# A change to a kernel

A Trainium2 kernel in raw Bass. Each change is traced through the code before it is run; then its result is given, and at the end why.

## The inputs

From the reference program:

~~~python
kernel_name = 'mk_adaln_ffn_d1_seqx_r2_f14d94'
~~~

The reference program's inputs, by name, type and shape:

~~~text
x: float32 [4, 1024, 1024]
fside_BxSxS_0: float32 [4, 1024, 1024]
cond_512: float32 [4, 256]
L0_cond_w: float32 [1024]
L0_cond_u: float32 [1024]
L0_ffn_W1: float32 [4096, 1024]
L0_ffn_W2: float32 [1024, 4096]
~~~

## The kernel

This version passes the check below. Lines that stand in the diff are not repeated here, as marked.

~~~python
from contextlib import ExitStack
import concourse.bass as bass
from concourse import mybir
P = 128
ALU = mybir.AluOpType
ACT = mybir.ActivationFunctionType
F16 = mybir.dt.float16
F32 = mybir.dt.float32
I16 = mybir.dt.int16
I32 = mybir.dt.int32
AX_X = mybir.AxisListType.X
CLIP = 30.0
EXP_CLIP = 10686474581524.463
DEN_MIN = 1e-8
QSTEP = 0.1
OUT_SCALE = 64.0
ACT_SCALE = 16.0
FREE = 1
V_LIMIT = 1000.0
def adaln_ffn_kernel(nc, x, fside, cond, w, u, w1, w2, out):
    B, HALVES, CT, _, T = x.shape
    TD = cond.shape[1]
    STEPS = w1.shape[0]
    DT = w2.shape[0]
    FT = w2.shape[2]
    FPS = FT // STEPS
    BLOCKS = B * HALVES
    ITER = STEPS // 2
    CHUNK = FPS * CT * P
    PIECE = CHUNK // ITER
    assert DT == STEPS == CT and HALVES == 2 and FPS == 4 and CHUNK == FT * P
    with ExitStack() as ctx:
        def sb(name, shape, dt):
            return ctx.enter_context(nc.sbuf_tensor(name, shape, dt))
        def sem(name):
            return ctx.enter_context(nc.semaphore(name))
        w1_half = nc.dram_tensor("w1_half", [STEPS, P, CHUNK], F16).ap()
        w2_half = nc.dram_tensor("w2_half", [DT, P, CHUNK], F16).ap()
        w1_full = w1.rearrange("s p j c m -> s p (j c m)")
        w2_full = w2.rearrange("s p f m -> s p (f m)")
        w_ring = sb("w_ring", [P, 4, CHUNK], F16)
        act = sb("act", [P, FT, 2, T], F16)
        mix = sb("mix", [P, 2, CT, 2, T], F16)
        w1_ring = w_ring[:, 0:2, :].rearrange("p s (j c m) -> p s j c m", j=FPS, c=CT)
        w2_ring = w_ring[:, 2:4, :].rearrange("p s (f m) -> p s f m", f=FT)
        w_gen = w_ring[:, :, :].bitcast(F32).rearrange("p (s a) n -> p s (a n)", s=2)
        w1_gen = w_gen.rearrange("p s (j c m) -> p s j c m", j=FPS, c=CT)
# ... lines 48 to 63 stand in the diff
        xy = sb("xy", [P, 2, T], F32)
        chk_full = sb("chk_full", [P, PIECE], F32)
        chk_half = sb("chk_half", [P, PIECE], F16)
        w_sb = sb("w_sb", [P, CT], F32)
        u_sb = sb("u_sb", [P, CT], F32)
        cond_sb = sb("cond_sb", [P, B, TD], F32)
        tsum = sb("tsum", [P, B], F32)
        tf = sb("tf", [P, B], F32)
# ... lines 72 to 93 stand in the diff
        s_ekp = sem("s_ekp")
        s_ekvp = sem("s_ekvp")
        s_denp = sem("s_denp")
        s_nump = sem("s_nump")
        s_ek = sem("s_ek")
# ... lines 99 to 104 stand in the diff
        s_nbwd = sem("s_nbwd")
        s_dbwd = sem("s_dbwd")
        s_carry = sem("s_carry")
        s_num1 = sem("s_num1")
        s_den1 = sem("s_den1")
# ... lines 110 to 115 stand in the diff
        s_mixhi = sem("s_mixhi")
        s_mix = sem("s_mix")
        s_w1 = [sem(f"s_w1_{k}") for k in range(2)]
# ... lines 119 to 125 stand in the diff
        s_y = sem("s_y")
        s_x = [sem(f"s_x{k}") for k in range(2)]
        s_res = [sem(f"s_res{k}") for k in range(2)]
        s_store = [sem(f"s_store{k}") for k in range(2)]
        s_chkload = sem("s_chkload")
        s_chk = sem("s_chk")
        s_vote = sem("s_vote")
        s_votes = sem("s_votes")
        s_flag = sem("s_flag")
        def begin_free(eng, sems):
            for x in sems:
# ... lines 137 to 146 stand in the diff
            begin_free(sp, s_store)
            sp.dma_start(w_sb[:], w).then_inc(s_const, 16)
            sp.dma_start(u_sb[:], u).then_inc(s_const, 16)
            sp.dma_start(cond_sb[:, :, :].rearrange("p b t -> p (b t)"),
                         cond.rearrange("(o b) t -> o (b t)", o=1).to_broadcast([P, B * TD])).then_inc(s_const, 16)
# ... lines 152 to 172 stand in the diff
            def residual(n, b, slot, i, k):
                sp.wait_ge(s_store[k], FREE + 16 * (ITER * n + i))
                sp.dma_start(xy[:, k, :], x[b, 1 - slot, 2 * i + k]).then_inc(s_x[k], 16)
            def store(n, b, slot, i, k):
                sp.wait_ge(s_res[k], FREE + ITER * n + i + 1)
                sp.dma_start(out[b, 1 - slot, 2 * i + k], xy[:, k, :]).then_inc(s_store[k], 16)
            def ffn_block(n, b, next_b, slot):
                for i in range(ITER):
                    if next_b is not None:
                        load_tile(CT * (n + 1) + i, CT * next_b + i, next_b, slot == 1, i)
                    if i == 0:
                        for k in range(2):
                            residual(n, b, slot, 0, k)
                    for k in range(2):
                        s = 2 * i + k
                        if not (next_b is None and i == ITER - 1):
                            sp.wait_ge(s_h, FREE + FT * n + FPS * (s + 1))
                            sp.dma_start(w_ring[:, k, :], w1_half[(s + 2) % STEPS]).then_inc(s_w1[k], 16)
                        if k == 0:
                            load_check(n, 0, i)
                for i in range(ITER):
                    if next_b is not None:
                        c = ITER + i
                        load_tile(CT * (n + 1) + c, CT * next_b + c, next_b, slot == 1, c)
                    for k in range(2):
                        d = 2 * i + k
                        if not (next_b is None and i == ITER - 1):
                            sp.wait_ge(s_y, DT * n + d + 1)
                            sp.dma_start(w_ring[:, 2 + k, :], w2_half[(d + 2) % DT]).then_inc(s_w2[k], 16)
                        if k == 0:
                            load_check(n, 1, i)
                        store(n, b, slot, i, k)
                        if i + 1 < ITER:
                            residual(n, b, slot, i + 1, k)
            each_block(sp, ffn_block, 0)
            for k in range(2):
                sp.wait_ge(s_store[k], FREE + 16 * ITER * BLOCKS)
            def general_block(n, b, next_b, slot):
                for c in range(CT):
                    load_tile(CT * n + c, CT * (B + b) + c, b, slot == 0, c)
                for k in range(2):
                    residual(n, b, slot, 0, k)
                for t in range(STEPS + DT):
                    k = t % 2
                    m = n - BLOCKS
                    if t < 2:
                        sp.wait_ge(s_y, DT * n)
                    elif t < STEPS + 2:
                        sp.wait_ge(s_h, FREE + FT * n + FPS * (t - 1))
                    else:
                        sp.wait_ge(s_y, DT * n + (t - STEPS - 1))
                    src = w1_full[t] if t < STEPS else w2_full[t - STEPS]
                    sp.dma_start(w_gen[:, k, :], src).then_inc(s_wgen[k], 16)
                    if t >= STEPS + 2:
                        d = t - STEPS - 2
                        store(n, b, slot, d // 2, k)
                        residual(n, b, slot, d // 2 + 1, k)
                for d in (DT - 2, DT - 1):
                    store(n, b, slot, d // 2, d % 2)
            sp.wait_ge(s_flag, 1)
            needs_general = sp.value_load(flag[0:1, 0:1], min_val=0, max_val=1)
            with sp.If(needs_general > 0):
                each_block(sp, general_block, BLOCKS)
                for k in range(2):
                    sp.wait_ge(s_store[k], FREE + 16 * ITER * 2 * BLOCKS)
# ... lines 238 to 260 stand in the diff
            def output(n, i, weights, parts, loaded, s_act, start):
# ... lines 262 to 267 stand in the diff
                        for p, rhs in enumerate(parts(f)):
                            mm = pe.matmul(y_ps[k][:, :], weights[:, k, f, :], rhs,
                                           start=(f == 0 and p == 0),
# ... lines 271 to 277 stand in the diff
                    output(n, i, w2_ring, lambda f: [act[:, f, p, :] for p in range(2)],
# ... lines 279 to 284 stand in the diff
                with pe.Fori(0, ITER) as i:
                    hidden(n, i, w1_gen, lambda c: [mix_gen[:, slot, c, :]],
                           lambda k: pe.wait_ge(s_wgen[k], 16 * (2 * ITER * m + i + 1)))
                with pe.Fori(0, ITER) as i:
                    output(n, i, w2_gen, lambda f: [act_gen[:, f, :]],
                           lambda k: pe.wait_ge(s_wgen[k], 16 * (2 * ITER * m + ITER + i + 1)), s_gelu, 0)
            pe.wait_ge(s_flag, 1)
            needs_general = pe.value_load(flag[0:1, 0:1], min_val=0, max_val=1)
            with pe.If(needs_general > 0):
# ... lines 294 to 300 stand in the diff
            nc.scalar.activation(w_sb[:, :], w_sb[:, :], ACT.Exp, scale=-1.0).then_inc(s_setup, 1)
            act_e.wait_ge(s_setup, 3)
# ... lines 303 to 332 stand in the diff
                for t in (2 * p, 2 * p + 1):
# ... lines 334 to 343 stand in the diff
                    g, pg = CT * (n + 1) + i, None if next_b is None else CT * next_b + i
                    for p in range(FPS):
                        quantise(n, i, p, 1.0 / QSTEP / OUT_SCALE)
                        gelus(n, i, p)
                        act_hi(n, i, p)
                        if p == 0 and next_b is not None:
                            exps(g, pg, late, i)
# ... lines 351 to 363 stand in the diff
                    exps(CT * n + c, CT * (B + b) + c, slot == 0, c)
                    tanh(CT * n + c)
                with act_e.Fori(0, ITER) as i:
                    for p in range(FPS):
                        for t in (2 * p, 2 * p + 1):
                            j = (t - 2) % FPS
# ... lines 370 to 377 stand in the diff
            needs_general = act_e.value_load(flag[0:1, 0:1], min_val=0, max_val=1)
            with act_e.If(needs_general > 0):
                each_block(act_e, general_block, BLOCKS)
        @block.vector
        def _(dve):
            v = nc.vector
            begin_free(dve, [s_gate, s_ekvp, s_dfwd, s_den1, s_den2, s_mix, s_chk, *s_alo, *s_res])
            v.memset(ones[:, :], 1.0)
            dve.wait_ge(s_const, 48)
            dve.wait_ge(s_setup, 2)
            v.reduce_sum(tsum[:, :], cond_sb[:, :, :], AX_X).then_inc(s_setup, 1)
            dve.wait_ge(s_setup, 4)
            v.tensor_scalar(tf[:, :], tf[:, :], 0.5, 0.5, ALU.mult, ALU.add).then_inc(s_setup, 1)
            dve.wait_ge(s_setup, 5)
            v.tensor_scalar(dfac[:, :], tf[:, :], 0.5, 0.5, ALU.mult, ALU.add).then_inc(s_setup, 1)
            v.tensor_scalar(ogain_gen[:, :], tf[:, :], 0.2, 0.8, ALU.mult, ALU.add).then_inc(s_setup, 1)
            dve.wait_ge(s_setup, 7)
# ... lines 395 to 477 stand in the diff
                    if late:
                        prefix(g, pg, b, c)
                    weigh(g)
                if part == 1:
                    forward(g, pg, late, b, c)
                    backward(g, late, b, c)
# ... lines 484 to 490 stand in the diff
                    j, s = t % FPS, STEPS * n + 2 * i + t // FPS
                    dve.wait_ge(s_ahi[j], s + 1)
                    v.scalar_tensor_tensor(out=act[:, 2 * FPS * i + t, 1, :], in0=a32[:, j, :], scalar=ACT_SCALE,
                                           in1=act[:, 2 * FPS * i + t, 0, :], op0=ALU.mult,
                                           op1=ALU.subtract).then_inc(s_alo[j], 1)
            def result(n, i, k, scale):
                dve.wait_ge(s_y, DT * n + 2 * i + k + 1)
                dve.wait_ge(s_x[k], 16 * (ITER * n + i + 1))
                v.scalar_tensor_tensor(out=xy[:, k, :], in0=y_ps[k][:, :], scalar=scale, in1=xy[:, k, :],
                                       op0=ALU.mult, op1=ALU.add).then_inc(s_res[k], 1)
            def check(n, phase, i):
                at = 2 * ITER * n + ITER * phase + i
                dve.wait_ge(s_chkload, 32 * (at + 1))
# ... lines 504 to 512 stand in the diff
                    for p in range(FPS):
                        act_lo(n, i, p)
                        if next_b is not None:
                            tile_part(p, CT * (n + 1) + i, CT * next_b + i, late, next_b, i, 1 - slot)
                    check(n, 0, i)
                with dve.Fori(0, ITER) as i:
                    for p in range(FPS):
                        if next_b is not None:
                            c = ITER + i
                            tile_part(p, CT * (n + 1) + c, CT * next_b + c, late, next_b, c, 1 - slot)
                        if p % 2 == 1:
                            result(n, i, p // 2, 1.0 / ACT_SCALE)
# ... lines 525 to 531 stand in the diff
            v.tensor_scalar(verdict[:, 2:3], verdict[:, 1:2], V_LIMIT ** 2, None, ALU.is_gt).then_inc(s_vote, 1)
            dve.wait_ge(s_vote, 3)
            v.tensor_tensor(verdict[:, 3:4], verdict[:, 0:1], verdict[:, 2:3], ALU.add).then_inc(s_vote, 1)
            dve.wait_ge(s_vote, 4)
            v.tensor_scalar(verdict[:, 3:4], verdict[:, 3:4], 1.0, None, ALU.min).then_inc(s_vote, 1)
            dve.wait_ge(s_votes, 1)
            v.tensor_scalar(flag[:, :], f_ps[0:1, 0:1], 1.0, None, ALU.min).then_inc(s_flag, 1)
            def general_block(n, b, next_b, slot):
                with dve.Fori(0, CT) as c:
                    g, pg, late = CT * n + c, CT * (B + b) + c, slot == 0
# ... lines 542 to 552 stand in the diff
                    sums(g, late, c)
                    divide(g, b, ogain_gen, mix_gen[:, slot, c, :]).then_inc(s_mix, 1)
                with dve.Fori(0, ITER) as i:
                    for k in range(2):
                        result(n, i, k, 1.0)
            dve.wait_ge(s_flag, 1)
            needs_general = dve.value_load(flag[0:1, 0:1], min_val=0, max_val=1)
            with dve.If(needs_general > 0):
                each_block(dve, general_block, BLOCKS)
def kernel(**inputs):
    import numpy as _np
    import concourse.bacc as _bacc
    from concourse import mybir as _mybir
    from concourse.bass_utils import run_bass_kernel_spmd as _run
    x, fside = _np.asarray(inputs["x"]), _np.asarray(inputs["fside_BxSxS_0"])
    w1, w2 = _np.asarray(inputs["L0_ffn_W1"]), _np.asarray(inputs["L0_ffn_W2"])
    B, S, C = x.shape
    F = w1.shape[0]
    CT, FT, T = C // 128, F // 128, S // 2
    def tiles(a):
        return a.reshape(B, 2, T, CT, 128).transpose(0, 1, 3, 4, 2)
    laid = {
        "x": tiles(x),
        "fside": tiles(fside),
        "cond": _np.asarray(inputs["cond_512"]),
        "w": _np.asarray(inputs["L0_cond_w"]).reshape(CT, 128).T,
        "u": _np.asarray(inputs["L0_cond_u"]).reshape(CT, 128).T,
        "w1": w1.reshape(FT // 4, 4, 128, CT, 128).transpose(0, 4, 1, 3, 2),
        "w2": w2.reshape(CT, 128, FT, 128).transpose(0, 3, 2, 1),
    }
    nc = _bacc.Bacc("TRN2", target_bir_lowering=False, num_devices=1)
    arrays, args = {}, []
    for name, a in laid.items():
        a = _np.ascontiguousarray(a)
        arrays[f"in_{name}_dram"] = a
        args.append(nc.dram_tensor(f"in_{name}_dram", a.shape, _mybir.dt.from_np(a.dtype), kind="ExternalInput").ap())
    out = nc.dram_tensor("out_0_dram", (B, 2, CT, 128, T), _mybir.dt.float32, kind="ExternalOutput").ap()
    adaln_ffn_kernel(nc, *args, out)
    r = _run(nc, [arrays], core_ids=[0])
    return r.results[0]["out_0_dram"].transpose(0, 1, 4, 2, 3).reshape(B, S, C)
~~~

## The check

Each version is built for the chip and then run in the instruction-level simulator with its race detector on. The run must end, and the outputs must be finite and agree with the reference within bounds. A version can fail by a data race, a semaphore race, a deadlock, NaN or inf, wrong values, a read of memory that it has not written, or a refusal by the build. The simulator fills memory that was never written with NaN and refuses most reads of bytes that still belong to an earlier tile. The race detector takes semaphore waits and drains, with what follows from them, as order. Queue order serves between TensorE's matmuls and transposes, except in the row-tile case below; on another engine it does not order a compute instruction's write after an earlier compute instruction's read, whatever the distance. It also counts as data races, when nothing orders them, two engines on one PSUM bank and 32-partition quadrant, reads included; two matmuls from different row tiles of one tiling mode into one bank and quadrant; and two Pool instructions in which different Q7 cores both read or both write the same 16 partitions, the cores being counted from each operand's start partition. A wait on an engine's compute instruction covers its earlier compute instructions. Most reads of SBUF or PSUM bytes last written under another tensor's name are refused, padding included.

## Change 1, to the kernel above

~~~diff
--- before.py
+++ after.py
@@ -48,16 +48,17 @@
         w2_gen = w_gen.rearrange("p s (f m) -> p s f m", f=FT)
         act_gen = act[:, :, :, :].bitcast(F32).rearrange("p f a t -> p f (a t)")
         mix_gen = mix[:, :, :, :, :].bitcast(F32).rearrange("p s c a t -> p s c (a t)")
-        V = sb("V", [P, T], F32)
-        R = sb("R", [P, T], F32)
-        EK = sb("EK", [P, T], F32)
-        BON = sb("BON", [P, T], F32)
-        EKV = sb("EKV", [P, T], F32)
-        NUM = sb("NUM", [P, T], F32)
-        DEN = sb("DEN", [P, T], F32)
-        VP = sb("VP", [P, T], F32)
-        EKP = sb("EKP", [P, T], F32)
-        EKVP = sb("EKVP", [P, T], F32)
+        V = sb("V", [P, 2, T], F32)
+        R = sb("R", [P, 2, T], F32)
+        EK = sb("EK", [P, 2, T], F32)
+        BON = sb("BON", [P, 2, T], F32)
+        EKV = sb("EKV", [P, 2, T], F32)
+        NUM = sb("NUM", [P, 2, T], F32)
+        DEN = sb("DEN", [P, 2, T], F32)
+        RCP = sb("RCP", [P, 2, T], F32)
+        VP = sb("VP", [P, 2, T], F32)
+        EKP = sb("EKP", [P, 2, T], F32)
+        EKVP = sb("EKVP", [P, 2, T], F32)
         carry = sb("carry", [P, 2, CT], F32)
         q16 = sb("q16", [P, 2, T], I16)
         a32 = sb("a32", [P, 4, T], F32)
@@ -72,22 +73,25 @@
         dfac = sb("dfac", [P, B], F32)
         ogain = sb("ogain", [P, B], F32)
         ogain_gen = sb("ogain_gen", [P, B], F32)
+        ogain_neg = sb("ogain_neg", [P, B], F32)
         decay = sb("decay", [P, B, CT], F32)
         bad = sb("bad", [P, BLOCKS * 2 * ITER], F32)
         vsum = sb("vsum", [P, BLOCKS * CT], F32)
         verdict = sb("verdict", [P, 4], F32)
         ones = sb("ones", [P, 1], F32)
         flag = sb("flag", [1, 1], I32)
-        h_ps = [ctx.enter_context(nc.psum_tensor(f"h_ps{j}", [P, T], F32)) for j in range(FPS)]
-        y_ps = [ctx.enter_context(nc.psum_tensor(f"y_ps{j}", [P, T], F32)) for j in range(2)]
-        f_ps = ctx.enter_context(nc.psum_tensor("f_ps", [P, 1], F32))
+        h_ps = [[ctx.enter_context(nc.psum_tensor(f"h_ps{k}{j}", [P, T], F32)) for j in range(FPS)] for k in range(2)]
+        Y_AT = FPS - 2
+        y_ps = h_ps[0][Y_AT:]
+        f_ps = h_ps[0][0]
         s_const = sem("s_const")
         s_setup = sem("s_setup")
+        s_w1cast0 = [sem(f"s_w1cast0_{k}") for k in range(2)]
         s_w1cast = sem("s_w1cast")
         s_w2cast = sem("s_w2cast")
-        s_v = sem("s_v")
-        s_r = sem("s_r")
-        s_vp = sem("s_vp")
+        s_v = [sem(f"s_v{k}") for k in range(2)]
+        s_r = [sem(f"s_r{k}") for k in range(2)]
+        s_vp = [sem(f"s_vp{k}") for k in range(2)]
         s_exps = sem("s_exps")
         s_expp = sem("s_expp")
         s_tanh = sem("s_tanh")
@@ -99,6 +103,7 @@
         s_ekv = sem("s_ekv")
         s_bon = sem("s_bon")
         s_vchk = sem("s_vchk")
+        s_vsq = sem("s_vsq")
         s_vbon = sem("s_vbon")
         s_nfwd = sem("s_nfwd")
         s_dfwd = sem("s_dfwd")
@@ -110,6 +115,9 @@
         s_num2 = sem("s_num2")
         s_den2 = sem("s_den2")
         s_den3 = sem("s_den3")
+        s_ln = sem("s_ln")
+        s_rcp0 = sem("s_rcp0")
+        s_newton = sem("s_newton")
         s_rcp = sem("s_rcp")
         s_gate = sem("s_gate")
         s_out = sem("s_out")
@@ -119,7 +127,7 @@
         s_w2 = [sem(f"s_w2_{k}") for k in range(2)]
         s_wgen = [sem(f"s_wgen_{k}") for k in range(2)]
         s_h = sem("s_h")
-        s_q = [sem(f"s_q{j}") for j in range(FPS)]
+        s_q = [[sem(f"s_q{k}{j}") for j in range(FPS)] for k in range(2)]
         s_gelu = [sem(f"s_gelu{j}") for j in range(FPS)]
         s_ahi = [sem(f"s_ahi{j}") for j in range(FPS)]
         s_alo = [sem(f"s_alo{j}") for j in range(FPS)]
@@ -137,10 +145,10 @@
                 eng.sem_inc(x, FREE)
         block = ctx.enter_context(nc.Block())
         def each_block(eng, do_block, first):
+            do_block(first, 0, 0, 0)
             with eng.Fori(0, B - 1) as b:
-                do_block(first + 2 * b, b, b, 0)
-                do_block(first + 2 * b + 1, b, b + 1, 1)
-            do_block(first + BLOCKS - 2, B - 1, B - 1, 0)
+                do_block(first + 1 + 2 * b, b, b + 1, 1)
+                do_block(first + 2 + 2 * b, b + 1, b + 1, 0)
             do_block(first + BLOCKS - 1, B - 1, None, 1)
         @block.sync
         def _(sp):
@@ -152,21 +160,31 @@
             def load_tile(g, pg, b, late, c):
                 if late:
                     sp.wait_ge(s_ekvp, FREE + pg)
-                    sp.dma_start(VP[:, :], fside[b, 0, c]).then_inc(s_vp, 16)
-                v_from, r_from = fside[b, int(late), c], x[b, int(late), c]
+                    sp.dma_start(VP[:, 0, :], fside[b, 0, c]).then_inc(s_vp[0], 16)
                 sp.wait_ge(s_gate, FREE + g)
-                sp.dma_start(R[:, :], r_from).then_inc(s_r, 16)
-                sp.dma_start(V[:, :], v_from).then_inc(s_v, 16)
+                sp.dma_start(R[:, 0, :], x[b, int(late), c]).then_inc(s_r[0], 16)
+                sp.dma_start(V[:, 0, :], fside[b, int(late), c]).then_inc(s_v[0], 16)
+            def load_first_tile(c):
+                k = c % 2
+                if c >= 2:
+                    sp.wait_ge(s_ekvp, FREE + c - 1)
+                sp.dma_start(VP[:, k, :], fside[0, 0, c]).then_inc(s_vp[k], 16)
+                if c >= 2:
+                    sp.wait_ge(s_gate, FREE + c - 1)
+                    sp.wait_ge(s_vsq, c - 1)
+                sp.dma_start(V[:, k, :], fside[0, 1, c]).then_inc(s_v[k], 16)
+                sp.dma_start(R[:, k, :], x[0, 1, c]).then_inc(s_r[k], 16)
             def load_check(n, phase, i):
                 full, half = ((w1_full, w1_half), (w2_full, w2_half))[phase]
                 sp.wait_ge(s_chk, FREE + 2 * ITER * n + ITER * phase + i)
                 sp.dma_start(chk_full[:, :], full[n].rearrange("p (i m) -> i p m", i=ITER)[i]).then_inc(s_chkload, 16)
                 sp.dma_start(chk_half[:, :], half[n].rearrange("p (i m) -> i p m", i=ITER)[i]).then_inc(s_chkload, 16)
             for c in range(CT):
-                load_tile(c, c, 0, True, c)
-            sp.wait_ge(s_w1cast, 16 * STEPS)
-            for k in range(2):
-                sp.dma_start(w_ring[:, k, :], w1_half[k]).then_inc(s_w1[k], 16)
+                load_first_tile(c)
+                if c < 2:
+                    sp.wait_ge(s_w1cast0[c], 16)
+                    sp.dma_start(w_ring[:, c, :], w1_half[c]).then_inc(s_w1[c], 16)
+            sp.wait_ge(s_w1cast, 16 * (STEPS - 2))
             sp.wait_ge(s_w2cast, 16 * DT)
             for k in range(2):
                 sp.dma_start(w_ring[:, 2 + k, :], w2_half[k]).then_inc(s_w2[k], 16)
@@ -238,23 +256,39 @@
         @block.gpsimd
         def _(pool):
             for c in range(STEPS):
-                pool.dma_start(w1_half[c], w1_full[c]).then_inc(s_w1cast, 16)
+                pool.dma_start(w1_half[c], w1_full[c]).then_inc(s_w1cast0[c] if c < 2 else s_w1cast, 16)
             for d in range(DT):
                 pool.dma_start(w2_half[d], w2_full[d]).then_inc(s_w2cast, 16)
-            pool.wait_ge(s_w1cast, 16 * STEPS)
+            pool.wait_ge(s_w1cast, 16 * (STEPS - 2))
             pool.wait_ge(s_w2cast, 16 * DT)
         @block.tensor
         def _(pe):
             begin_free(pe, [s_h])
+            def bank_free(n, i, k, j):
+                pe.wait_ge(s_q[k][j], FREE + ITER * n + i)
+                if k == 0 and j >= Y_AT:
+                    pe.wait_ge(s_res[j - Y_AT], FREE + ITER * n)
+            def first_hidden():
+                for k in range(2):
+                    pe.wait_ge(s_w1[k], 16)
+                for c in range(CT):
+                    pe.wait_ge(s_mix, FREE + c + 1)
+                    for k in range(2):
+                        for j in range(FPS):
+                            for p in range(2):
+                                mm = pe.matmul(h_ps[k][j][:, :], w1_ring[:, k, j, c, :], mix[:, 0, c, p, :],
+                                               start=(c == 0 and p == 0), stop=(c == CT - 1 and p == 1))
+                            if c == CT - 1:
+                                mm.then_inc(s_h, 1)
             def hidden(n, i, weights, parts, loaded):
                 pe.wait_ge(s_mix, FREE + CT * (n + 1))
                 for k in range(2):
                     loaded(k)
                     for j in range(FPS):
-                        pe.wait_ge(s_q[j], FREE + STEPS * n + 2 * i + k)
+                        bank_free(n, i, k, j)
                         for c in range(CT):
                             for p, rhs in enumerate(parts(c)):
-                                mm = pe.matmul(h_ps[j][:, :], weights[:, k, j, c, :], rhs,
+                                mm = pe.matmul(h_ps[k][j][:, :], weights[:, k, j, c, :], rhs,
                                                start=(c == 0 and p == 0),
                                                stop=(c == CT - 1 and p == len(parts(c)) - 1))
                         mm.then_inc(s_h, 1)
@@ -262,6 +296,7 @@
                 for k in range(2):
                     loaded(k)
                     pe.wait_ge(s_res[k], FREE + ITER * n + i)
+                    pe.wait_ge(s_q[0][Y_AT + k], FREE + ITER * (n + 1))
                     for f in range(FT):
                         if k == 0:
                             pe.wait_ge(s_act[f % FPS], start + STEPS * n + f // FPS + 1)
@@ -271,7 +306,10 @@
                                            stop=(f == FT - 1 and p == len(parts(f)) - 1))
                     mm.then_inc(s_y, 1)
             def ffn_block(n, b, next_b, slot):
-                with pe.Fori(0, ITER) as i:
+                first = isinstance(n, int) and n == 0
+                if first:
+                    first_hidden()
+                with pe.Fori(int(first), ITER) as i:
                     hidden(n, i, w1_ring, lambda c: [mix[:, slot, c, p, :] for p in range(2)],
                            lambda k: pe.wait_ge(s_w1[k], 16 * (ITER * n + i + 1)))
                 with pe.Fori(0, ITER) as i:
@@ -279,6 +317,7 @@
                            lambda k: pe.wait_ge(s_w2[k], 16 * (ITER * n + i + 1)), s_alo, FREE)
             each_block(pe, ffn_block, 0)
             pe.wait_ge(s_vote, 5)
+            pe.wait_ge(s_q[0][0], FREE + ITER * BLOCKS)
             pe.matmul(f_ps[0:1, 0:1], verdict[:, 3:4], ones[:, :], start=True, stop=True).then_inc(s_votes, 1)
             def general_block(n, b, next_b, slot):
                 m = n - BLOCKS
@@ -294,7 +333,7 @@
                 each_block(pe, general_block, BLOCKS)
         @block.scalar
         def _(act_e):
-            begin_free(act_e, s_q)
+            begin_free(act_e, [*s_q[0], *s_q[1]])
             act_e.wait_ge(s_const, 48)
             nc.scalar.activation(w_sb[:, :], w_sb[:, :], ACT.Exp).then_inc(s_setup, 1)
             act_e.wait_ge(s_setup, 1)
@@ -303,30 +342,54 @@
             nc.scalar.activation(tf[:, :], tsum[:, :], ACT.Tanh, scale=0.5).then_inc(s_setup, 1)
             def exps(g, pg, late, c):
                 if late:
-                    act_e.wait_ge(s_vp, 16 * (pg + 1))
+                    act_e.wait_ge(s_vp[0], 16 * (pg + 1 - CT // 2))
                     act_e.wait_ge(s_dfwd, FREE + g)
-                    nc.scalar.activation(EKP[:, :], VP[:, :], ACT.Exp).then_inc(s_expp, 1)
-                act_e.wait_ge(s_v, 16 * (g + 1))
+                    nc.scalar.activation(EKP[:, 0, :], VP[:, 0, :], ACT.Exp).then_inc(s_expp, 1)
+                act_e.wait_ge(s_v[0], 16 * (g + 1 - CT // 2))
                 act_e.wait_ge(s_den1, FREE + g)
-                nc.scalar.activation(EK[:, :], V[:, :], ACT.Exp).then_inc(s_exps, 1)
+                nc.scalar.activation(EK[:, 0, :], V[:, 0, :], ACT.Exp).then_inc(s_exps, 1)
                 act_e.wait_ge(s_den2, FREE + g)
-                nc.scalar.activation(BON[:, :], V[:, :], ACT.Exp, bias=u_sb[:, bass.ds(c, 1)]).then_inc(s_exps, 1)
+                nc.scalar.activation(BON[:, 0, :], V[:, 0, :], ACT.Exp, bias=u_sb[:, bass.ds(c, 1)]).then_inc(s_exps, 1)
             def tanh(g):
-                act_e.wait_ge(s_r, 16 * (g + 1))
-                nc.scalar.activation(R[:, :], R[:, :], ACT.Tanh, scale=0.5).then_inc(s_tanh, 1)
-            def mix_hi(g, slot, c, used):
+                act_e.wait_ge(s_r[0], 16 * (g + 1 - CT // 2))
+                nc.scalar.activation(R[:, 0, :], R[:, 0, :], ACT.Tanh, scale=0.5).then_inc(s_tanh, 1)
+            def first_exps(c):
+                k, uses = c % 2, c // 2 + 1
+                act_e.wait_ge(s_vp[k], 16 * uses)
+                if c >= 2:
+                    act_e.wait_ge(s_dfwd, FREE + c - 1)
+                nc.scalar.activation(EKP[:, k, :], VP[:, k, :], ACT.Exp).then_inc(s_expp, 1)
+                act_e.wait_ge(s_v[k], 16 * uses)
+                if c >= 2:
+                    act_e.wait_ge(s_den2, FREE + c - 1)
+                nc.scalar.activation(EK[:, k, :], V[:, k, :], ACT.Exp).then_inc(s_exps, 1)
+                nc.scalar.activation(BON[:, k, :], V[:, k, :], ACT.Exp, bias=u_sb[:, c:c + 1]).then_inc(s_exps, 1)
+                if c >= 1:
+                    act_e.wait_ge(s_vsq, c)
+                nc.scalar.activation(a32[:, 0, :], V[:, k, :], ACT.Square,
+                                     accum_out=vsum[:, c:c + 1]).then_inc(s_vsq, 1)
+                act_e.wait_ge(s_r[k], 16 * uses)
+                nc.scalar.activation(R[:, k, :], R[:, k, :], ACT.Tanh, scale=0.5).then_inc(s_tanh, 1)
+            def first_reciprocal(c):
+                k = c % 2
+                act_e.wait_ge(s_den3, c + 1)
+                if c >= 2:
+                    act_e.wait_ge(s_out, c - 1)
+                nc.scalar.activation(RCP[:, k, :], DEN[:, k, :], ACT.Ln).then_inc(s_ln, 1)
+                act_e.wait_ge(s_ln, c + 1)
+                nc.scalar.activation(RCP[:, k, :], RCP[:, k, :], ACT.Exp, scale=-1.0).then_inc(s_rcp0, 1)
+            def mix_hi(g, slot, c, k=0):
                 act_e.wait_ge(s_out, g + 1)
-                act_e.wait_ge(s_h, FREE + used)
-                nc.scalar.activation(mix[:, slot, c, 0, :], NUM[:, :], ACT.Copy).then_inc(s_mixhi, 1)
+                nc.scalar.activation(mix[:, slot, c, 0, :], NUM[:, k, :], ACT.Copy).then_inc(s_mixhi, 1)
             def quantise(n, i, p, scale):
                 for t in (2 * p, 2 * p + 1):
-                    j = t % FPS
+                    k, j = t // FPS, t % FPS
                     act_e.wait_ge(s_h, FREE + FT * n + 2 * FPS * i + t + 1)
-                    nc.scalar.activation(q16[:, t % 2, :], h_ps[j][:, :], ACT.Copy, scale=scale).then_inc(s_q[j], 1)
+                    nc.scalar.activation(q16[:, t % 2, :], h_ps[k][j][:, :], ACT.Copy, scale=scale).then_inc(s_q[k][j], 1)
             def gelus(n, i, p):
                 for t in (2 * p, 2 * p + 1):
                     j, s = t % FPS, STEPS * n + 2 * i + t // FPS
-                    act_e.wait_ge(s_q[j], FREE + s + 1)
+                    act_e.wait_ge(s_q[t // FPS][j], FREE + ITER * n + i + 1)
                     act_e.wait_ge(s_alo[j], FREE + s)
                     nc.scalar.activation(a32[:, j, :], q16[:, t % 2, :], ACT.Gelu_apprx_tanh, scale=QSTEP).then_inc(s_gelu[j], 1)
             def act_hi(n, i, p):
@@ -334,10 +397,14 @@
                     j, s = t % FPS, STEPS * n + 2 * i + t // FPS
                     act_e.wait_ge(s_gelu[j], s + 1)
                     nc.scalar.activation(act[:, 2 * FPS * i + t, 0, :], a32[:, j, :], ACT.Copy, scale=ACT_SCALE).then_inc(s_ahi[j], 1)
-            with act_e.Fori(0, CT) as c:
-                exps(c, c, True, c)
-                tanh(c)
-                mix_hi(c, 0, c, 0)
+            first_exps(0)
+            for c in range(CT):
+                if c + 1 < CT:
+                    first_exps(c + 1)
+                if c >= 1:
+                    mix_hi(c - 1, 0, c - 1, (c - 1) % 2)
+                first_reciprocal(c)
+            mix_hi(CT - 1, 0, CT - 1, (CT - 1) % 2)
             def ffn_block(n, b, next_b, slot):
                 late = slot == 1
                 with act_e.Fori(0, ITER) as i:
@@ -351,13 +418,14 @@
                         if p == 1 and next_b is not None:
                             tanh(g)
                     if next_b is not None:
-                        mix_hi(g, 1 - slot, i, FT * n)
+                        act_e.wait_ge(s_h, FREE + FT * n)
+                        mix_hi(g, 1 - slot, i)
                 if next_b is not None:
                     with act_e.Fori(0, ITER) as i:
                         g = CT * (n + 1) + ITER + i
                         exps(g, CT * next_b + ITER + i, late, ITER + i)
                         tanh(g)
-                        mix_hi(g, 1 - slot, ITER + i, FT * n)
+                        mix_hi(g, 1 - slot, ITER + i)
             each_block(act_e, ffn_block, 0)
             def general_block(n, b, next_b, slot):
                 with act_e.Fori(0, CT) as c:
@@ -370,8 +438,8 @@
                             act_e.wait_ge(s_gelu[j], STEPS * n + 2 * i + ((t - 2) // FPS + 1 if t >= 2 else 0))
                         quantise(n, i, p, 1.0 / QSTEP)
                         for t in (2 * p, 2 * p + 1):
-                            j, s = t % FPS, STEPS * n + 2 * i + t // FPS
-                            act_e.wait_ge(s_q[j], FREE + s + 1)
+                            j = t % FPS
+                            act_e.wait_ge(s_q[t // FPS][j], FREE + ITER * n + i + 1)
                             nc.scalar.activation(act_gen[:, 2 * FPS * i + t, :], q16[:, t % 2, :],
                                                  ACT.Gelu_apprx_tanh, scale=QSTEP).then_inc(s_gelu[j], 1)
             act_e.wait_ge(s_flag, 1)
@@ -395,83 +463,98 @@
             v.tensor_scalar(ogain_gen[:, :], ogain_gen[:, :], 0.5, None, ALU.mult).then_inc(s_setup, 1)
             dve.wait_ge(s_setup, 8)
             v.tensor_scalar(ogain[:, :], ogain_gen[:, :], OUT_SCALE, None, ALU.mult).then_inc(s_setup, 1)
+            v.tensor_scalar(ogain_neg[:, :], ogain_gen[:, :], -OUT_SCALE, None, ALU.mult).then_inc(s_setup, 1)
             for b in range(B):
                 v.tensor_scalar(decay[:, b, :], w_sb[:, :], dfac[:, b:b + 1], None, ALU.mult).then_inc(s_setup, 1)
-            dve.wait_ge(s_setup, 9 + B)
+            dve.wait_ge(s_setup, 10 + B)
             def dec(b, c):
                 return decay[:, b, bass.ds(c, 1)].to_broadcast([P, T])
-            def prefix(g, pg, b, c):
+            def prefix(g, pg, b, c, k=0):
                 dve.wait_ge(s_expp, pg + 1)
                 dve.wait_ge(s_dfwd, FREE + g)
-                v.tensor_scalar(EKP[:, :], EKP[:, :], EXP_CLIP, None, ALU.min).then_inc(s_ekp, 1)
+                v.tensor_scalar(EKP[:, k, :], EKP[:, k, :], EXP_CLIP, None, ALU.min).then_inc(s_ekp, 1)
                 dve.wait_ge(s_ekp, pg + 1)
-                v.tensor_tensor(EKVP[:, :], EKP[:, :], VP[:, :], ALU.mult).then_inc(s_ekvp, 1)
+                v.tensor_tensor(EKVP[:, k, :], EKP[:, k, :], VP[:, k, :], ALU.mult).then_inc(s_ekvp, 1)
                 dve.wait_ge(s_ekvp, FREE + pg + 1)
-                v.tensor_tensor_scan(EKP[:, :], dec(b, c), EKP[:, :], 0.0, ALU.mult, ALU.add).then_inc(s_denp, 1)
-                v.tensor_tensor_scan(EKVP[:, :], dec(b, c), EKVP[:, :], 0.0, ALU.mult, ALU.add).then_inc(s_nump, 1)
-            def weigh(g):
+                v.tensor_tensor_scan(EKP[:, k, :], dec(b, c), EKP[:, k, :], 0.0, ALU.mult, ALU.add).then_inc(s_denp, 1)
+                v.tensor_tensor_scan(EKVP[:, k, :], dec(b, c), EKVP[:, k, :], 0.0, ALU.mult, ALU.add).then_inc(s_nump, 1)
+            def weigh(g, k=0, first=False):
                 dve.wait_ge(s_exps, 2 * g + 1)
-                dve.wait_ge(s_mix, FREE + g)
-                v.tensor_scalar(EK[:, :], EK[:, :], EXP_CLIP, None, ALU.min).then_inc(s_ek, 1)
-                v.scalar_tensor_tensor(out=EKV[:, :], in0=V[:, :], scalar=1.0, in1=V[:, :], op0=ALU.mult, op1=ALU.mult,
-                                       accum_out=vsum[:, bass.ds(g, 1)]).then_inc(s_vchk, 1)
+                if not first:
+                    dve.wait_ge(s_mix, FREE + g)
+                elif g >= 2:
+                    dve.wait_ge(s_mix, FREE + g - 1)
+                v.tensor_scalar(EK[:, k, :], EK[:, k, :], EXP_CLIP, None, ALU.min).then_inc(s_ek, 1)
+                if not first:
+                    v.scalar_tensor_tensor(out=EKV[:, k, :], in0=V[:, k, :], scalar=1.0, in1=V[:, k, :], op0=ALU.mult,
+                                           op1=ALU.mult, accum_out=vsum[:, bass.ds(g, 1)]).then_inc(s_vchk, 1)
+                    dve.wait_ge(s_vchk, g + 1 - CT)
                 dve.wait_ge(s_ek, g + 1)
-                dve.wait_ge(s_vchk, g + 1)
-                v.tensor_tensor(EKV[:, :], EK[:, :], V[:, :], ALU.mult).then_inc(s_ekv, 1)
+                v.tensor_tensor(EKV[:, k, :], EK[:, k, :], V[:, k, :], ALU.mult).then_inc(s_ekv, 1)
                 dve.wait_ge(s_exps, 2 * g + 2)
-                v.scalar_tensor_tensor(out=BON[:, :], in0=BON[:, :], scalar=EXP_CLIP, in1=EK[:, :],
+                v.scalar_tensor_tensor(out=BON[:, k, :], in0=BON[:, k, :], scalar=EXP_CLIP, in1=EK[:, k, :],
                                        op0=ALU.min, op1=ALU.subtract).then_inc(s_bon, 1)
-            def forward(g, pg, late, b, c):
-                n0 = EKVP[:, T - 1:T] if late else 0.0
-                d0 = EKP[:, T - 1:T] if late else 0.0
+            def forward(g, pg, late, b, c, k=0):
+                n0 = EKVP[:, k, T - 1:T] if late else 0.0
+                d0 = EKP[:, k, T - 1:T] if late else 0.0
                 if late:
                     dve.wait_ge(s_denp, pg + 1)
                     dve.wait_ge(s_nump, pg + 1)
                 dve.wait_ge(s_ekv, g + 1)
-                v.tensor_tensor_scan(NUM[:, :], dec(b, c), EKV[:, :], n0, ALU.mult, ALU.add).then_inc(s_nfwd, 1)
-                v.tensor_tensor_scan(DEN[:, :], dec(b, c), EK[:, :], d0, ALU.mult, ALU.add).then_inc(s_dfwd, 1)
+                v.tensor_tensor_scan(NUM[:, k, :], dec(b, c), EKV[:, k, :], n0, ALU.mult, ALU.add).then_inc(s_nfwd, 1)
+                v.tensor_tensor_scan(DEN[:, k, :], dec(b, c), EK[:, k, :], d0, ALU.mult, ALU.add).then_inc(s_dfwd, 1)
                 dve.wait_ge(s_bon, g + 1)
-                v.tensor_tensor(V[:, :], BON[:, :], V[:, :], ALU.mult).then_inc(s_vbon, 1)
-            def backward(g, late, b, c):
+                v.tensor_tensor(V[:, k, :], BON[:, k, :], V[:, k, :], ALU.mult).then_inc(s_vbon, 1)
+            def backward(g, late, b, c, k=0):
                 n0 = 0.0 if late else carry[:, 0, bass.ds(c, 1)]
                 d0 = 0.0 if late else carry[:, 1, bass.ds(c, 1)]
                 dve.wait_ge(s_nfwd, g + 1)
-                v.tensor_tensor_scan(EKV[:, ::-1], dec(b, c), EKV[:, ::-1], n0, ALU.mult, ALU.add).then_inc(s_nbwd, 1)
+                v.tensor_tensor_scan(EKV[:, k, ::-1], dec(b, c), EKV[:, k, ::-1], n0, ALU.mult, ALU.add).then_inc(s_nbwd, 1)
                 dve.wait_ge(s_dfwd, FREE + g + 1)
-                v.tensor_tensor_scan(EK[:, ::-1], dec(b, c), EK[:, ::-1], d0, ALU.mult, ALU.add).then_inc(s_dbwd, 1)
-            def keep_carry(g, c):
-                v.tensor_copy(carry[:, 0, bass.ds(c, 1)], EKV[:, 0:1]).then_inc(s_carry, 1)
-                v.tensor_copy(carry[:, 1, bass.ds(c, 1)], EK[:, 0:1]).then_inc(s_carry, 1)
-            def sums(g, late, c):
+                v.tensor_tensor_scan(EK[:, k, ::-1], dec(b, c), EK[:, k, ::-1], d0, ALU.mult, ALU.add).then_inc(s_dbwd, 1)
+            def keep_carry(g, c, k):
+                v.tensor_copy(carry[:, 0, bass.ds(c, 1)], EKV[:, k, 0:1]).then_inc(s_carry, 1)
+                v.tensor_copy(carry[:, 1, bass.ds(c, 1)], EK[:, k, 0:1]).then_inc(s_carry, 1)
+            def sums(g, late, c, k=0):
                 dve.wait_ge(s_nfwd, g + 1)
                 dve.wait_ge(s_nbwd, g + 1)
-                v.tensor_tensor(NUM[:, :], NUM[:, :], EKV[:, :], ALU.add).then_inc(s_num1, 1)
+                v.tensor_tensor(NUM[:, k, :], NUM[:, k, :], EKV[:, k, :], ALU.add).then_inc(s_num1, 1)
                 dve.wait_ge(s_dfwd, FREE + g + 1)
                 dve.wait_ge(s_dbwd, g + 1)
                 if late:
-                    keep_carry(g, c)
-                v.tensor_tensor(DEN[:, :], DEN[:, :], EK[:, :], ALU.add).then_inc(s_den1, 1)
+                    keep_carry(g, c, k)
+                v.tensor_tensor(DEN[:, k, :], DEN[:, k, :], EK[:, k, :], ALU.add).then_inc(s_den1, 1)
                 dve.wait_ge(s_num1, g + 1)
                 dve.wait_ge(s_vbon, g + 1)
-                v.tensor_tensor(NUM[:, :], NUM[:, :], V[:, :], ALU.add).then_inc(s_num2, 1)
+                v.tensor_tensor(NUM[:, k, :], NUM[:, k, :], V[:, k, :], ALU.add).then_inc(s_num2, 1)
                 dve.wait_ge(s_den1, FREE + g + 1)
-                v.tensor_tensor(DEN[:, :], DEN[:, :], BON[:, :], ALU.add).then_inc(s_den2, 1)
+                v.tensor_tensor(DEN[:, k, :], DEN[:, k, :], BON[:, k, :], ALU.add).then_inc(s_den2, 1)
                 dve.wait_ge(s_den2, FREE + g + 1)
-                v.tensor_scalar(DEN[:, :], DEN[:, :], DEN_MIN, None, ALU.max).then_inc(s_den3, 1)
+                v.tensor_scalar(DEN[:, k, :], DEN[:, k, :], DEN_MIN, None, ALU.max).then_inc(s_den3, 1)
                 dve.wait_ge(s_num2, g + 1)
                 dve.wait_ge(s_tanh, g + 1)
-                v.scalar_tensor_tensor(out=NUM[:, :], in0=R[:, :], scalar=1.0, in1=NUM[:, :],
+                v.scalar_tensor_tensor(out=NUM[:, k, :], in0=R[:, k, :], scalar=1.0, in1=NUM[:, k, :],
                                        op0=ALU.add, op1=ALU.mult).then_inc(s_gate, 1)
-            def divide(g, b, gain, dst):
+            def divide(g, b, gain, dst, k=0):
                 dve.wait_ge(s_den3, g + 1)
-                v.reciprocal(DEN[:, :], DEN[:, :]).then_inc(s_rcp, 1)
+                v.reciprocal(DEN[:, k, :], DEN[:, k, :]).then_inc(s_rcp, 1)
                 dve.wait_ge(s_gate, FREE + g + 1)
-                dve.wait_ge(s_rcp, g + 1)
-                return v.scalar_tensor_tensor(out=dst, in0=NUM[:, :], scalar=gain[:, bass.ds(b, 1)],
-                                              in1=DEN[:, :], op0=ALU.mult, op1=ALU.mult)
-            def mix_lo(g, slot, c):
+                dve.wait_ge(s_rcp, g + 1 - CT)
+                return v.scalar_tensor_tensor(out=dst, in0=NUM[:, k, :], scalar=gain[:, bass.ds(b, 1)],
+                                              in1=DEN[:, k, :], op0=ALU.mult, op1=ALU.mult)
+            def first_divide(g, gain, k):
+                dve.wait_ge(s_rcp0, g + 1)
+                v.tensor_tensor(DEN[:, k, :], DEN[:, k, :], RCP[:, k, :], ALU.mult).then_inc(s_newton, 1)
+                dve.wait_ge(s_newton, 2 * g + 1)
+                v.scalar_tensor_tensor(out=RCP[:, k, :], in0=DEN[:, k, :], scalar=2.0, in1=RCP[:, k, :],
+                                       op0=ALU.subtract, op1=ALU.mult).then_inc(s_newton, 1)
+                dve.wait_ge(s_gate, FREE + g + 1)
+                dve.wait_ge(s_newton, 2 * g + 2)
+                v.scalar_tensor_tensor(out=NUM[:, k, :], in0=NUM[:, k, :], scalar=gain, in1=RCP[:, k, :],
+                                       op0=ALU.mult, op1=ALU.mult).then_inc(s_out, 1)
+            def mix_lo(g, slot, c, k=0):
                 dve.wait_ge(s_mixhi, g + 1)
-                v.tensor_tensor(mix[:, slot, c, 1, :], NUM[:, :], mix[:, slot, c, 0, :],
+                v.tensor_tensor(mix[:, slot, c, 1, :], NUM[:, k, :], mix[:, slot, c, 0, :],
                                 ALU.subtract).then_inc(s_mix, 1)
             def tile_part(part, g, pg, late, b, c, slot):
                 if part == 0:
@@ -484,7 +567,7 @@
                 if part == 2:
                     sums(g, late, c)
                 if part == 3:
-                    divide(g, b, ogain, NUM[:, :]).then_inc(s_out, 1)
+                    divide(g, b, ogain, NUM[:, 0, :]).then_inc(s_out, 1)
                     mix_lo(g, slot, c)
             def act_lo(n, i, p):
                 for t in (2 * p, 2 * p + 1):
@@ -504,9 +587,19 @@
                 v.scalar_tensor_tensor(out=chk_half[:, :], in0=chk_full[:, :], scalar=1.0, in1=chk_half[:, :],
                                        op0=ALU.mult, op1=ALU.not_equal,
                                        accum_out=bad[:, bass.ds(at, 1)]).then_inc(s_chk, 1)
-            with dve.Fori(0, CT) as c:
-                for part in range(4):
-                    tile_part(part, c, c, True, 0, c, 0)
+            for c in range(CT):
+                k = c % 2
+                prefix(c, c, 0, c, k)
+                weigh(c, k, True)
+                forward(c, c, True, 0, c, k)
+                backward(c, True, 0, c, k)
+                if c >= 1:
+                    first_divide(c - 1, ogain_neg[:, 0:1], 1 - k)
+                sums(c, True, c, k)
+                if c >= 1:
+                    mix_lo(c - 1, 0, c - 1, 1 - k)
+            first_divide(CT - 1, ogain_neg[:, 0:1], (CT - 1) % 2)
+            mix_lo(CT - 1, 0, CT - 1, (CT - 1) % 2)
             def ffn_block(n, b, next_b, slot):
                 late = slot == 1
                 with dve.Fori(0, ITER) as i:
@@ -525,7 +618,8 @@
                     check(n, 1, i)
             each_block(dve, ffn_block, 0)
             dve.wait_ge(s_chk, FREE + 2 * ITER * BLOCKS)
-            dve.wait_ge(s_vchk, BLOCKS * CT)
+            dve.wait_ge(s_vchk, BLOCKS * CT - CT)
+            dve.wait_ge(s_vsq, CT)
             v.reduce_sum(verdict[:, 0:1], bad[:, :], AX_X).then_inc(s_vote, 1)
             v.reduce_max(verdict[:, 1:2], vsum[:, :], AX_X).then_inc(s_vote, 1)
             dve.wait_ge(s_vote, 2)
@@ -542,11 +636,11 @@
                     if late:
                         prefix(g, pg, b, c)
                     dve.wait_ge(s_exps, 2 * g + 1)
-                    v.tensor_scalar(EK[:, :], EK[:, :], EXP_CLIP, None, ALU.min).then_inc(s_ek, 1)
+                    v.tensor_scalar(EK[:, 0, :], EK[:, 0, :], EXP_CLIP, None, ALU.min).then_inc(s_ek, 1)
                     dve.wait_ge(s_ek, g + 1)
-                    v.tensor_tensor(EKV[:, :], EK[:, :], V[:, :], ALU.mult).then_inc(s_ekv, 1)
+                    v.tensor_tensor(EKV[:, 0, :], EK[:, 0, :], V[:, 0, :], ALU.mult).then_inc(s_ekv, 1)
                     dve.wait_ge(s_exps, 2 * g + 2)
-                    v.scalar_tensor_tensor(out=BON[:, :], in0=BON[:, :], scalar=EXP_CLIP, in1=EK[:, :],
+                    v.scalar_tensor_tensor(out=BON[:, 0, :], in0=BON[:, 0, :], scalar=EXP_CLIP, in1=EK[:, 0, :],
                                            op0=ALU.min, op1=ALU.subtract).then_inc(s_bon, 1)
                     forward(g, pg, late, b, c)
                     backward(g, late, b, c)
~~~

### Trace

1. The diff in order.
 - V, R, EK, BON, EKV, NUM, DEN, VP, EKP and EKVP get two slots; RCP is new.
 - `ogain_neg` is new; `h_ps` becomes 2×4 banks, with `y_ps` and `f_ps` aliased into it.
 - Semaphores: `s_w1cast0`, split `s_v/s_r/s_vp`, `s_vsq`, `s_ln`, `s_rcp0`, `s_newton`, split `s_q`.
 - `each_block` is rotated so that block 0 stands outside the loop.
 - SP gets `load_first_tile`; w1 halves 0 and 1 are loaded early.
 - Pool increments `s_w1cast0[c]` for the first two casts.
 - PE gets `bank_free` and `first_hidden`, and extra waits before the outputs and the vote.
 - ACT gets `first_exps` and `first_reciprocal`; `mix_hi` loses its `s_h` wait to its callers.
 - DVE functions take `k` and `first`; `first_divide` is new; the first-block loop is unrolled and skewed; the `s_vchk` and `s_rcp` counts drop by CT.

2. PSUM. `h_ps` holds eight [P, T] tensors, which must cover eight banks, with `y_ps = h_ps[0][2:]` and `f_ps = h_ps[0][0]`. Does a hidden matmul overwrite y before DVE has read it? `pe.wait_ge(s_res[j - Y_AT], FREE + ITER * n)` covers all results of block n-1. Does an output overwrite h before quantise? `pe.wait_ge(s_q[0][Y_AT + k], FREE + ITER * (n + 1))` covers all ITER quantisations. The vote matmul waits on `s_q[0][0]` at `FREE + ITER * BLOCKS`. The aliasing closes.

3. `first_hidden` leaves eight groups open at once, each in its own tensor. With one bank per tensor, the `start` at c = 0, p = 0 clears only its own bank, as the Trainium skill's PSUM page describes the zero region. It raises `s_h` eight times, which is trip i = 0 of `hidden`; the loop then begins at `int(first)` = 1. For later blocks `first` is False, since n is an expression. Counts agree.

4. SP loads. For c = 2, k = 0: VP waits `s_ekvp` ≥ FREE+1, so EKVP of tile 0 has read VP. V waits `s_gate` ≥ FREE+1 and `s_vsq` ≥ 1, so tile 0's DVE uses and its Square are over. R is also covered by the gate. Afterwards `load_tile` uses slot 0 with CT/2 uses spent: at g = CT, `16 * (g + 1 - CT // 2)` is the next load on `s_v[0]`. Counts agree.

5. Does the skewed prologue hang? ACT order: exps(0), exps(1), reciprocal(0), exps(2), mix_hi(0), reciprocal(1). DVE order: tile 0 through sums(0); then prefix to backward of tile 1, first_divide(0), sums(1), mix_lo(0). reciprocal(0) needs `s_den3` ≥ 1, from sums(0), which needs tanh(0): present. exps(2) needs `s_den2` ≥ FREE+1 and loads gated on tile 0: present. mix_hi(0) needs `s_out` ≥ 1, from first_divide(0), which needs `s_rcp0` ≥ 1: present. mix_lo(0) needs mix_hi(0). No cycle appears, and the last tile drains the same way.

6. Reciprocal values. Exp(-Ln(DEN)) gives r; DVE forms DEN·r, then (DEN·r − 2)·r, which is −1/DEN after one Newton step. The gain is `ogain_neg`, carrying −OUT_SCALE, so the sign comes back positive. DEN is at least 1e-8, so Ln stays finite. Ln and Exp on RCP are ordered by `s_ln`; the DVE write of DEN follows `s_rcp0`; reuse of RCP waits `s_out` ≥ c−1. Nothing is left open there.

7. The sum of squares has moved. Formerly DVE did it and waited on `s_vchk`. Now ACT runs, after BON, `nc.scalar.activation(a32[:, 0, :], V[:, k, :], ACT.Square, accum_out=...)` with `s_vsq`. V[k] is later overwritten on DVE: `v.tensor_tensor(V[:, k, :], BON[:, k, :], V[:, k, :], ALU.mult)`, after waits on `s_ekv` and `s_bon`. Does any wait put Square(c) before that write?

8. Tile 0. DVE's ACT waits before the V write are `s_expp` ≥ 1, `s_exps` ≥ 1 and `s_exps` ≥ 2. The last is raised by the BON exp. Square(0) is the instruction after BON on ACT, so the wait on BON covers earlier ACT work and not Square. `s_ekv`, `s_bon`, `s_nump` and the like are DVE's own counters. `s_tanh` ≥ 1, which would cover Square(0), is waited on in `sums`, after `forward`. `s_vsq` is waited on by SP, by ACT's next Square, and by DVE only before the vote. So the read of V[:, 0, :] and the write of V[:, 0, :] are unordered.

9. Tile 1. DVE has by then waited `s_tanh` ≥ 1, which covers first_exps(0), and `s_exps` ≥ 4, which is BON(1). Square(1) again lies behind BON(1). `first_divide(0)` with its `s_rcp0` wait follows `forward` of tile 1. V[:, 1, :] is exposed likewise.

10. Tile 2, to test whether the gap is general. DVE ended trip 1 with mix_lo(0), waiting `s_mixhi` ≥ 1. ACT issues mix_hi(0) after first_exps(2), so that wait covers Square(2). From c = 2 on, mix_lo(c−2) closes the gap, which leaves it at tiles 0 and 1.

11. Could ACT's side order it instead? The Square would have to precede the DVE write by a chain from its own increment or from that of a later ACT compute instruction; at tile 0 the chain from `s_vsq` runs to SP's load of tile 2 and to Square(1), neither of which feeds DVE's forward of tile 0. The Trainium skill's overview says the engines run in parallel and synchronise only through semaphores, so the several DVE instructions between BON's wait and the write give distance but no order.

12. Remaining places. Square's scratch a32[0] is serialised by `s_vsq`; the later Gelu into a32[0] follows `s_h`, which depends on all `s_mix`, hence on mix_hi(CT−1), behind every Square. NUM reuse at tile c is behind mix_lo(c−2), whose increment `weigh` waits on. EK reuse waits `s_den2` of c−2. These close.

13. Forecast: the unordered pair on V at tiles 0 and 1 stands on every schedule, because the detector goes by waits and not by time. No hang, build refusal or value fault precedes it in the printed lines. A data race between ACT's Square read and DVE's write of V is expected.

Verdict before the run: it fails with a data race (chance of passing: 6 in 100).

### Result

The version failed with a data race.

~~~text
RaceCondition: Single-core race (core 0)
WRITE(V) without proper synchronization with prior op READ(V) which is Activation instruction #7, but this WRITE is only synchronized with Activation instructions through #6.
Prior Instruction I-4098 : ACT Activation out=[dt.float32@a32_set:[[2048, 128], [1, 512]], dt.float32@vsum_set:[[64, 128], [1, 1]]] in=[dt.float32@V_set:[[1024, 128], [1, 512]], 0, 1, 0] func=ActivationFunctionType.Square  update:S[s_vsq]++1
Current Instruction I-5907 : DVE TensorTensor wait:S[s_bon]>=1 out=[dt.float32@V_set:[[1024, 128], [1, 512]]] in=[dt.float32@BON_set:[[1024, 128], [1, 512]], dt.float32@V_set:[[1024, 128], [1, 512]]] op=AluOpType.mult  update:S[s_vbon]++1
~~~

## Trying a fix

Step 8 found this: `READ(V)`, Activation instruction #7, is Square(0), and DVE's V write is synchronised only through #6, the BON exp. Step 9 names tile 1. DVE must wait for Square's own `s_vsq` count before each `forward`; the first-block loop serves both tiles.

~~~diff
--- before.py
+++ after.py
@@ -592,4 +592,5 @@
                 prefix(c, c, 0, c, k)
                 weigh(c, k, True)
+                dve.wait_ge(s_vsq, c + 1)
                 forward(c, c, True, 0, c, k)
                 backward(c, True, 0, c, k)
~~~

Square(c) brings `s_vsq` to c + 1, so every V write in the first block follows its Square. Square(c) needs nothing from `forward(c)`, hence no cycle, and each later increment follows ACT's own wait on the earlier count. What remains is a second fault hidden behind this one, in the Ln reciprocal, the accumulated sums or the aliased PSUM banks; a recount of those waits closes, so a pass is more likely. Chance of passing: 85 in 100.

The patched version passed the check.

The run confirms that one wait orders both exposed tiles and that the Ln reciprocal, the sums and the aliased banks pass in the simulator; on a chip the patched version was not run. The fault is cured with more order than needed: the wait also holds back `forward`'s NUM and DEN scans, which need no Square. From tile 2 it repeats order already there. So the "must" of the try is too strict: a wait just before the V write at tiles 0 and 1 is enough, and `s_tanh` ≥ c + 1, which ACT raises after Square(c), would serve as well.

## Why change 1 failed

The deciding rule is the check's: a wait on an engine's compute instruction covers its earlier compute instructions, not a later one.

In the passing kernel DVE computed the squares itself, and `dve.wait_ge(s_vchk, g + 1)` preceded the V write. With `first=True` that pair is skipped, and at tiles 0 and 1 no wait took its place.

The Trainium skill's overview page says that unsynchronised access to one memory is a real hazard, so a chip is exposed too: `vsum`, which feeds the `flag` decision, could be wrong.

The trace in hindsight. Step 8 decided it. Steps 9 and 10 recount correctly: tile 1 is exposed too, since `s_rcp0` ≥ 1 is waited on only after its `forward`, and from tile 2 the `s_mixhi` wait covers the Square.

Two slips. In step 1: "`mix_hi` loses its `s_h` wait to its callers". Only the first ACT loop of `ffn_block` regains `act_e.wait_ge(s_h, FREE + FT * n)`; the second loop and the prologue have none. In step 3, "For later blocks `first` is False, since n is an expression" does not hold for the last block: its n is the integer `BLOCKS - 1`, and `first` is False there because `n == 0` fails. Neither slip touches the outcome.

The patched version leaves the other places of steps 2 to 6 and 12 as they were, so in the simulator they hold.

To carry over. When a read moves to another engine, find the wait that orders it before the next overwrite of that buffer; a wait on that engine's preceding instruction does not cover the newly added one behind it.
